# A change to a kernel

A Trainium2 kernel in raw Bass. Each change is traced through the code before it is run; then its result is given, and at the end why.

## The inputs

From the reference program:

~~~python
kernel_name = 'mk_perceiver_d2_seqx_r4_7ed8b7'
~~~

The reference program's inputs, by name, type and shape:

~~~text
x: float32 [16, 64, 256]
ctx_768: float32 [16, 1601, 192]
mask_BxS_bf1: bool [16, 64]
mask_BxS2_bf1: bool [16, 1601]
L0_xattn_Wq: float32 [256, 256]
L0_xattn_bq: float32 [256]
L0_xattn_Wk: float32 [192, 256]
L0_xattn_bk: float32 [256]
L0_xattn_Wv: float32 [192, 256]
L0_xattn_bv: float32 [256]
L0_xattn_Wo: float32 [256, 256]
L0_xattn_bo: float32 [256]
L0_attn_Wh: float32 [256, 256]
L0_attn_bh: float32 [256]
L0_attn_Wq: float32 [256, 256]
L0_attn_bq: float32 [256]
L0_attn_Wk: float32 [256, 256]
L0_attn_bk: float32 [256]
L0_attn_Wv: float32 [256, 256]
L0_attn_bv: float32 [256]
L0_attn_beta: float32 [256]
L0_attn_ln_w: float32 [256]
L0_attn_ln_b: float32 [256]
L0_attn_Wo: float32 [256, 256]
L0_attn_bo: float32 [256]
L0_ffn_gate_w: float32 [16, 256]
L0_ffn_w_gate: float32 [16, 256, 128]
L0_ffn_w_up: float32 [16, 256, 128]
L0_ffn_w_down: float32 [16, 128, 256]
L0_ffn_ws_gate: float32 [256, 128]
L0_ffn_ws_up: float32 [256, 128]
L0_ffn_ws_down: float32 [128, 256]
L1_xattn_Wq: float32 [256, 128]
L1_xattn_Wk: float32 [192, 128]
L1_xattn_Wv: float32 [192, 256]
L1_xattn_W_film_in: float32 [256, 512]
L1_xattn_b_film_in: float32 [512]
L1_xattn_W_film_out: float32 [256, 512]
L1_xattn_b_film_out: float32 [512]
L1_xattn_g_norm_in: float32 [256]
L1_xattn_b_norm_in: float32 [256]
L1_xattn_g_norm_out: float32 [256]
L1_xattn_b_norm_out: float32 [256]
L1_xattn_g_ffn: float32 [256]
L1_xattn_b_ffn: float32 [256]
L1_xattn_W1: float32 [256, 1024]
L1_xattn_b1: float32 [1024]
L1_xattn_W2: float32 [1024, 256]
L1_xattn_b2: float32 [256]
L1_xattn_log_dt: float32 [256]
L1_xattn_A_re: float32 [256, 64]
L1_xattn_A_im: float32 [256, 64]
L1_xattn_C_re: float32 [256, 64]
L1_xattn_C_im: float32 [256, 64]
L1_xattn_D_skip: float32 [256]
L1_xattn_mod_gate: float32 []
L1_attn_q_w: float32 [256, 256]
L1_attn_k_w: float32 [256, 256]
L1_attn_v_w: float32 [256, 256]
L1_attn_w1: float32 [32, 256]
L1_attn_w2: float32 [1024, 32]
L1_attn_conv_w: float32 [1024, 3]
L1_attn_bt_w: float32 [32, 256]
L1_attn_bt_b: float32 [32]
L1_attn_o_w: float32 [256, 512]
L1_attn_omega: float32 [1, 1, 1, 2]
L1_attn_phi: float32 [1, 1, 1, 2]
L1_ffn_gate_w: float32 [256, 8]
L1_ffn_w1: float32 [8, 256, 1024]
L1_ffn_w2: float32 [8, 1024, 256]
~~~

## The kernel

This version passes the check below. Parts that the changes do not touch are left out, as marked.

~~~python
from contextlib import ExitStack
import concourse.bass as bass
from concourse import mybir
ALU = mybir.AluOpType
ACT = mybir.ActivationFunctionType
AX = mybir.AxisListType
F32 = mybir.dt.float32
U32 = mybir.dt.uint32
U8 = mybir.dt.uint8
ds = bass.ds
P = 128
B, T, D = 16, 64, 256
TILES = B * T // P
KD = D // P
C, CH = 192, 96
NK = 1601
KC = -(-NK // P)
# ... lines 18 to 23 left out
class Core:
# ... lines 25 to 27 left out
        self.ident = ctx.enter_context(nc.sbuf_tensor("ident", [P, P], F32))
# ... lines 29 to 32 left out
        self.zero = ctx.enter_context(nc.sbuf_tensor("zero_column", [P, 1], F32))
# ... lines 34 to 37 left out
        for sem, value in waits:
# ... lines 39 to 41 left out
    def sem(self, name):
        return self.ctx.enter_context(self.nc.semaphore(name))
# ... lines 44 to 46 left out
            def sem(name):
                taken.append(stack.enter_context(self.nc.semaphore(name)))
                return taken[-1]
# ... lines 50 to 61 left out
    def __init__(self, sem, eng, base=0):
        self.sem, self.eng, self.base, self.n = sem, eng, base, 0
    def step(self, ins):
        ins.then_inc(self.sem, 1)
        self.n += 1
# ... lines 67 to 70 left out
    def link(self, ins):
        self.step(ins)
        self.wait()
class LayerNorm:
    def __init__(self, core, stack, name, transposed=True, source=None, affine=None):
        self.core, self.name = core, name
        self.source, self.affine = source or core.x, affine
        nc = core.nc
        sb = lambda n, s: stack.enter_context(nc.sbuf_tensor(f"{name}_ln_{n}", s, F32))
        self.stats = sb("stats", [P, TILES, 6])
        self.mv = sb("mean_var", [P, TILES, 2])
# ... lines 82 to 159 left out
def cross_attention(core):
    nc, ins, ps, flat = core.nc, core.ins, core.psum, core.flat
    DH, PAIRS = 16, 8
    with ExitStack() as stack:
        sb = lambda n, s: stack.enter_context(nc.sbuf_tensor(f"xa_{n}", s, F32))
        sem = lambda n: core.sem(f"xa_{n}")
# ... lines 166 to 171 left out
        pair_mask = sb("pair_mask", [P, 2])
# ... lines 173 to 176 left out
        prob = sb("prob", [P, 2, NK])
        probT = sb("probT", [P, KC, P])
# ... lines 179 to 182 left out
        oT = sb("oT", [P, 2, 2, T])
# ... lines 184 to 189 left out
        max_step, max_ready = sem("max_step"), sem("max_ready")
        e_lo, e_hi = sem("exp_lo"), sem("exp_hi")
        t_ps, t_act, t_dve = sem("probs_turned"), sem("probT_by_act"), sem("probT_by_dve")
        pv_done, sum_step, o_ready = sem("pv_done"), sem("sum_step"), sem("o_ready")
        o_turned, oT_ready, y_ps, x_done = sem("o_turned"), sem("oT_ready"), sem("y_in_psum"), sem("x_done")
# ... lines 195 to 387 left out
    nc, ins, ps = core.nc, core.ins, core.psum
    PAIRS = TILES // 2
    with ExitStack() as stack:
        sb = lambda n, s: stack.enter_context(nc.sbuf_tensor(f"la_{n}", s, F32))
        sem = lambda n: core.sem(f"la_{n}")
# ... lines 393 to 396 left out
        gain, bias = sb("gain", [P, D]), sb("bias", [P, D])
# ... lines 398 to 404 left out
        stats, mv, std = sb("stats", [P, 2, 6]), sb("mv", [P, 2, 2]), sb("std", [P, 2])
# ... lines 406 to 411 left out
        step, var_ready, std_ready, gated = sem("vector_step"), sem("var_ready"), sem("std_ready"), sem("gated")
        affine = sem("affine_step")
        turned, gT_ready, y_ps, x_done = sem("gated_turned"), sem("gT_ready"), sem("y_in_psum"), sem("x_done")
# ... lines 415 to 550 left out
def experts_top2(core):
    nc, ins, ps = core.nc, core.ins, core.psum
    E, M, SCALE = 16, 128, 2.5
    with ExitStack() as stack:
        sb = lambda n, s, t=F32: stack.enter_context(nc.sbuf_tensor(f"m2_{n}", s, t))
        sem = lambda n: core.sem(f"m2_{n}")
# ... lines 557 to 561 left out
        top, at = sb("top", [P, TILES, 8]), sb("at", [P, TILES, 8], U32)
# ... lines 563 to 571 left out
        r_ps, r_sb, step, made = sem("router_in_psum"), sem("scores_ready"), sem("route_step"), sem("index_made")
        gu_ps, silu_sb, hid_sb, y_ps, x_done = sem("gate_up_in_psum"), sem("silu_ready"), sem("hidden_ready"), sem("y_in_psum"), sem("x_done")
# ... lines 574 to 693 left out
        self.core = core
# ... lines 695 to 780 left out
        sb = lambda n, s: stack.enter_context(nc.sbuf_tensor(f"powers_{n}", s, F32))
# ... lines 782 to 813 left out
def topk_attention(core, xn, cT, ln):
    nc, ins, ps, flat = core.nc, core.ins, core.psum, core.flat
    H, DH, PAIRS, TOP = 4, 32, 2, 32
    MASKED, TAKEN = 1e30, -3e38
    with ExitStack() as stack:
        sb = lambda n, s, t=F32: stack.enter_context(nc.sbuf_tensor(f"tk_{n}", s, t))
        sem = lambda n: core.sem(f"tk_{n}")
# ... lines 821 to 827 left out
        s, left = sb("scores", [P, 2, NK]), sb("left", [P, 2, NK])
# ... lines 829 to 836 left out
        w_loaded, q_ps, q_sb, qw_ps, qw_sb = sem("weights_loaded"), sem("q_in_psum"), sem("q_ready"), sem("qw_in_psum"), sem("qw_ready")
        tm_ready, fold_ready, qwt_ready, mask_ready = sem("token_mask"), sem("fold_ready"), sem("qw_tile_ready"), sem("mask_ready")
        ctx_loaded = [sem(f"ctx_loaded{i}") for i in range(2)]
        s_ps, s_sb, step, picked, top_ready = sem("scores_in_psum"), sem("scores_ready"), sem("pick_step"), sem("picked"), sem("top_ready")
        c_done, e_done, a_ready, scale_ready = sem("cT_ready"), sem("exp_done"), sem("attn_ready"), sem("scale_ready")
        t_ps, t_sb, c_ps, cs_ready, f_ps, f_sb = sem("attn_turned"), sem("attnT_ready"), sem("c_in_psum"), sem("c_scaled"), sem("c_folded"), sem("folded_ready")
# ... lines 843 to 926 left out
            def weigh(i, h, g):
                n = 4 * i + 2 * h + g
                pe.wait_ge(a_ready, n + 1)
                pe.wait_ge(cs_ready, n)
                pe.wait_ge(f_sb, n)
                for c in (KC - 1, *range(KC - 1)):
                    mm = nc.tensor.transpose(flat[0:width(c), TCOL + c * P:TCOL + (c + 1) * P],
                                             e_all[:, c * P:c * P + width(c)], core.ident[:])
                    if c in (KC - 1, KC - 2):
                        mm.then_inc(t_ps, 1)
                pe.wait_ge(t_sb, 2 * n + 2)
                for c in range(KC):
                    mm = nc.tensor.matmul(flat[:, CCOL:CCOL + C], aT[0:width(c), c, :], ctx[0:width(c), h, c, :],
                                          start=(c == 0), stop=(c == KC - 1))
                mm.then_inc(c_ps, 1)
                pe.wait_ge(cs_ready, n + 1)
                for c in range(2):
                    mm = nc.tensor.matmul(ps[0:CH, 4, c * T:(c + 1) * T], cs[:, c * CH:(c + 1) * CH], fold[:],
                                          start=True, stop=True)
                mm.then_inc(f_ps, 1)
# ... lines 947 to 1031 left out
def filtered_ffn(core, xn, cT, kernel):
    nc, ins, ps = core.nc, core.ins, core.psum
    HID = 1024
    NT = TILES * P
    with ExitStack() as stack:
        sb = lambda n, s: stack.enter_context(nc.sbuf_tensor(f"ff_{n}", s, F32))
        sem = lambda n: core.sem(f"ff_{n}")
# ... lines 1039 to 1042 left out
        gain, bias = sb("gain", [P, D]), sb("bias", [P, D])
# ... lines 1044 to 1048 left out
        step, conv, y_ready = sem("step"), [sem(f"filtered{k}") for k in range(KD)], sem("y_ready")
        y_ps, xt_ready, h_ps, h_sb, f_ps, f_done, affine = sem("y_turned"), sem("xt_ready"), sem("hidden_in_psum"), sem("hidden_ready"), sem("ffn_in_psum"), sem("ffn_added"), sem("affine")
        with ExitStack() as inner:
# ... lines 1052 to 1054 left out
            def _(sp):
                for dst, n in ((params, "params"), (gate, None), (wv, "wv"), (wf, "film"), (film_bias, "film_bias"),
                               (w1, "w1"), (w2, "w2"), (b1, "b1"), (b2, "b2")):
                    src = ins["ff_" + n] if n else ins["ff_gate"].broadcast_to([P, 1])
# ... lines 1059 to 1100 left out
            def _(dve):
# ... lines 1102 to 1113 left out
                batch = lambda a, k: a[:, k, :].rearrange("p (b t) -> p b t", b=B)
# ... lines 1115 to 1146 left out
        with ExitStack() as inner:
# ... lines 1148 to 1173 left out
            def _(act):
                ln.scalar(act)
                g = 0
                for n in range(2):
                    for j in range(HID // P):
                        act.wait_ge(h_ps, g + 1)
                        nc.scalar.activation(hid[:, j, n * 512:(n + 1) * 512], ps[:, 4 + g % 4, :], ACT.Gelu,
                                             bias=b1[:, j:j + 1]).then_inc(h_sb, 1)
# ... lines 1182 to 1188 left out
        with ExitStack() as inner:
# ... lines 1190 to 1195 left out
            def _(dve):
# ... lines 1197 to 1201 left out
                c.link(nc.vector.tensor_tensor(ln.xn[:], ln.xn[:], wide(bias), ALU.add))
                c.link(nc.vector.tensor_tensor(core.x[:], core.x[:], ln.xn[:], ALU.add))
def filtered_cross_attention(core):
    nc = core.nc
    with ExitStack() as stack:
        ln = LayerNorm(core, stack, "tk")
        cT = stack.enter_context(nc.sbuf_tensor("cT", [CH, 2, TILES * P], F32))
        topk_attention(core, ln.xn, cT, ln)
        filtered_ffn(core, ln.xn, cT, core.filter.kernel)
def path_attention(core):
    nc, ins, ps, flat = core.nc, core.ins, core.psum, core.flat
    G, NT = 4, TILES * P
    LEVELS = (2, 4, 8, 16, 32)
    with ExitStack() as stack:
        sb = lambda n, s: stack.enter_context(nc.sbuf_tensor(f"pa_{n}", s, F32))
        sem = lambda n: core.sem(f"pa_{n}")
        w, wb, q, k = (sb(n, [P, G, NT]) for n in ("w", "wb", "q", "k"))
        v2 = sb("v2", [P, B, P])
        wo = sb("wo", [P, KD, 2, D])
        upper, mincl = sb("upper", [P, P]), sb("minus_upper_incl", [P, P])
        same = sb("same_block", [P, P])
# ... lines 1223 to 1228 stand in the diff
        with ExitStack() as inner:
            ln = LayerNorm(core, inner, "pa")
            isb = lambda n, s: inner.enter_context(nc.sbuf_tensor(f"pa_{n}", s, F32))
            w1, w2 = isb("w1", [P, KD, 32]), isb("w2", [32, 2, G, P])
            w32 = isb("w32", [32, NT])
# ... lines 1234 to 1240 left out
            step, p_ps, p_sb = sem("step"), sem("proj_in_psum"), sem("proj_ready")
            l_ps, l_sb, r_ps, r_sb = sem("low_in_psum"), sem("low_ready"), sem("raw_in_psum"), sem("raw_ready")
# ... lines 1243 to 1246 left out
            SLABS = [("k", k), ("q", q), ("beta", wb)]
            @block.sync
            def _(sp):
                for dst, n in ((w1, "w1"), (w2, "w2"), (conv, "conv"), (bb, "beta_bias"), (wv, "wv"), (wo, "wo")):
                    sp.dma_start(dst[:], ins["pa_" + n]).then_inc(w_loaded, 16)
# ... lines 1252 to 1256 left out
            def _(pool):
# ... lines 1258 to 1264 left out
                select(upper[:], [[1, P]], -1, -1, 0.0)
                select(mincl[:], [[1, P]], 0, -1, 0.0)
                select(first[:], [[-1, P]], -1, 1, 0.0)
                for h in range(2):
                    rows = slice(T * h, T * h + T)
                    select(below[rows, :], [[-1, T]], -1, 1, 0.0)
                    select(causal[rows, :], [[-1, T]], 0, 1, -1e30)
# ... lines 1272 to 1275 left out
                same_blocks(2, same[:])
                c.link(g.tensor_tensor(firstT[:], same[:], upper[:], ALU.mult))
                c.link(g.tensor_scalar(firstT[:], firstT[:], -1.0, None, ALU.mult))
                c.link(g.tensor_tensor(first[:], same[:], first[:], ALU.mult))
                c.link(g.tensor_scalar(first[:], first[:], -1.0, None, ALU.mult))
                for n, s in enumerate(LEVELS):
                    m = levelT[:, n, :]
                    same_blocks(2 * s, m)
# ... lines 1284 to 1289 stand in the diff
            def _(pe):
                ln.tensor(pe)
                pe.wait_ge(w_loaded, 6 * 16)
                for n in range(2):
                    pe.wait_ge(ln.xnT_ready, 2 * n + 2)
# ... lines 1295 to 1313 left out
                for g in range(G):
                    if g:
                        pe.wait_ge(r_sb, 4 * g)
                    for a in range(2):
                        for n in range(2):
                            nc.tensor.matmul(ps[:, 2 * a + n, :], w2[:, a, g, :], w32[:, n * 512:(n + 1) * 512],
                                             start=True, stop=True).then_inc(r_ps, 1)
# ... lines 1321 to 1326 left out
                pe.wait_ge(r_sb, 16)
# ... lines 1328 to 1338 left out
            def _(act):
                ln.scalar(act)
                for n in range(2):
                    act.wait_ge(l_ps, n + 1)
                    nc.scalar.activation(w32[:, n * 512:(n + 1) * 512], ps[0:32, 4 + n, :], ACT.Copy).then_inc(l_sb, 1)
                act.wait_ge(w_loaded, 6 * 16)
                m = 0
                for g in range(G):
                    for a in range(2):
                        for n in range(2):
                            act.wait_ge(r_ps, 4 * g + 2 * a + n + 1)
                            act.wait_ge(c_done, 2 * g)
                            nc.scalar.activation(raw[:, a, n * 512:(n + 1) * 512], ps[:, 2 * a + n, :],
                                                 ACT.Copy).then_inc(r_sb, 1)
                    for _ in range(3):
                        kind, dst = SLABS[m // G]
                        for n in range(2):
                            act.wait_ge(p_ps, 2 * m + n + 1)
                            o = dst[:, m % G, n * 512:(n + 1) * 512]
                            if kind == "beta":
                                nc.scalar.activation(o, ps[:, 6 + n, :], ACT.Sigmoid, bias=bb[:, m % G:m % G + 1]).then_inc(p_sb, 1)
                            else:
                                nc.scalar.activation(o, ps[:, 6 + n, :], ACT.Copy).then_inc(p_sb, 1)
                        m += 1
                    act.wait_ge(c_done, 2 * g + 2)
                    nc.scalar.activation(ab[:], ab[:], ACT.Silu, bias=core.zero[:]).then_inc(s_done, 1)
                    for n in range(2):
                        act.wait_ge(n_ps, 2 * g + n + 1)
                        nc.scalar.activation(ab[:, 0, n * 512:(n + 1) * 512], ps[:, 4 + n, :], ACT.Sqrt,
                                             bias=eps[:]).then_inc(n_sb, 1)
                for n in range(4):
                    act.wait_ge(v_ps, n + 1)
                    nc.scalar.activation(v2[:, 4 * n:4 * n + 4, :].rearrange("p b c -> p (b c)"), ps[:, n, :],
                                         ACT.Copy).then_inc(v_sb, 1)
            @block.vector
            def _(dve):
# ... lines 1375 to 1381 left out
                for g in range(G):
                    dve.wait_ge(r_sb, 4 * g + 4)
                    dve.wait_ge(n_used, g)
                    for a in range(2):
                        src, o = by(raw[:, a, :]), by(ab[:, a, :])
                        c.link(v.tensor_scalar(o, src, conv[:, a, g, 2:3], None, ALU.mult))
                        c.link(v.scalar_tensor_tensor(o[:, :, 1:T], src[:, :, 0:T - 1], conv[:, a, g, 1:2], o[:, :, 1:T],
                                                      ALU.mult, ALU.add))
                        v.scalar_tensor_tensor(o[:, :, 2:T], src[:, :, 0:T - 2], conv[:, a, g, 0:1], o[:, :, 2:T],
                                               ALU.mult, ALU.add).then_inc(c_done, 1)
                    dve.wait_ge(s_done, g + 1)
                    wide = lambda a: a.unsqueeze(1).broadcast_to([P, B, T])
# ... lines 1394 to 1396 left out
                    c.link(v.tensor_tensor(wg, wg, ab[:, 1, :], ALU.add))
                    v.tensor_tensor(ab[:, 1, :], wg, wg, ALU.mult).then_inc(sq_done, 1)
                    dve.wait_ge(n_sb, 2 * g + 2)
                    c.link(v.reciprocal(ab[:, 0, :], ab[:, 0, :]))
                    v.tensor_tensor(wg, wg, ab[:, 0, :], ALU.mult).then_inc(n_used, 1)
# ... lines 1402 to 1536 stand in the diff
                        for r in range(2):
                            mm = mmul(ps[:, t, 0:D], oT[:, c, r, t * P:(t + 1) * P],
                                      wo[:, c, r, :], start=(c + r == 0), stop=(c + r == 2))
# ... lines 1540 to 1613 stand in the diff
                                    ALU.add).then_inc(y_done, 1)
def expert_choice(core):
    nc, ins, ps = core.nc, core.ins, core.psum
    E, HID, CAP = 8, 1024, 16
    J, SLOTS = HID // P, B * CAP
    NT, PER = TILES * P, SLOTS // TILES
    with ExitStack() as stack:
        sb = lambda n, s, t=F32: stack.enter_context(nc.sbuf_tensor(f"ec_{n}", s, t))
        sem = lambda n: core.sem(f"ec_{n}")
# ... lines 1623 to 1628 left out
        top = sb("top", [E, B, 8])
# ... lines 1630 to 1638 left out
        made, g_ps, step, shifted, e_done, p_ready = (sem(n) for n in ("made", "scores_in_psum", "step", "shifted", "exp_done", "p_ready"))
        pt_ps, pt_sb, slot_ready, st_ps, hot_ready, weighted = (sem(n) for n in ("p_turned", "pT_ready", "slots_ready", "slots_turned", "hot_ready", "hot_weighted"))
        xin_ps, xin_sb, h_ps, h_sb, y_ps, y_sb = (sem(n) for n in ("xin_in_psum", "xin_ready", "hidden_in_psum", "hidden_ready", "y_in_psum", "y_ready"))
# ... lines 1642 to 1644 left out
        def _(sp):
            def load(e, s):
                sp.dma_start(w1[:, s], ins["ec_w1"][ds(e, 1)].rearrange("a p k n -> p (a k) n")).then_inc(e_loaded[s], 16)
                sp.dma_start(w2[:, s], ins["ec_w2"][ds(e, 1)].rearrange("a p j n -> p (a j) n")).then_inc(e_loaded[s], 16)
# ... lines 1649 to 1651 left out
            with sp.Fori(0, E // 2 - 1) as i:
                for s in range(2):
                    sp.wait_ge(y_ps, 2 * (2 * i + s) + 2)
# ... lines 1655 to 1665 left out
        def _(pe):
            mmul = nc.tensor.matmul
# ... lines 1668 to 1757 left out
        def _(dve):
# ... lines 1759 to 1762 left out
            logits = ps[:, 4, 0:TILES * E].rearrange("p (t e) -> p t e", e=E)
# ... lines 1764 to 1796 left out
        core = Core(nc, ctx, ins)
        start(core)
        core.filter = None
# ... lines 1800 to 1886 left out
def kernel(**inputs):
# ... lines 1888 to 1892 left out
    for name, a in laid_out({k: np.asarray(v) for k, v in inputs.items()}, np).items():
        a = np.ascontiguousarray(a)
        arrays[f"in_{name}"] = a
        ins[name] = nc.dram_tensor(f"in_{name}", a.shape, mybir.dt.from_np(a.dtype), kind="ExternalInput").ap()
# ... lines 1897 to 1901 left out
~~~

## The check

Each version is built for the chip and then run in the instruction-level simulator with its race detector on. The run must end, and the outputs must be finite and agree with the reference within bounds. A version can fail by a data race, a semaphore race, a deadlock, NaN or inf, wrong values, a read of memory that it has not written, or a refusal by the build. The simulator fills memory that was never written with NaN and refuses most reads of bytes that still belong to an earlier tile.

## Change 1, to the kernel above

~~~diff
--- before.py
+++ after.py
@@ -1223,6 +1223,8 @@
         levelT = sb("levelT", [P, len(LEVELS), P])
         first, firstT = sb("minus_first", [P, P]), sb("minus_firstT", [P, P])
         below, causal = sb("below", [P, T]), sb("causal", [P, T])
+        upper_c, first_c, firstT_c, ident_c = (sb(n, [P, T]) for n in
+            ("upper_compact", "minus_first_compact", "minus_firstT_compact", "ident_compact"))
         pair_mask = sb("pair_mask", [P, 2])
         masks, chained = sem("masks"), sem("mask_step")
         proj_done = sem("projected")
@@ -1284,6 +1286,11 @@
                     c.link(g.tensor_tensor(m, m, same[:], ALU.subtract))
                     c.link(g.tensor_tensor(same[:], m, same[:], ALU.add))
                     c.link(g.tensor_tensor(m, m, upper[:], ALU.mult))
+                c.link(g.tensor_tensor(mincl[:], mincl[:], same[:], ALU.mult))
+                for compact, full in ((upper_c, upper), (first_c, first), (firstT_c, firstT), (ident_c, core.ident)):
+                    for h in range(2):
+                        rows = slice(T * h, T * h + T)
+                        c.link(g.tensor_copy(compact[rows, :], full[rows, rows]))
                 same_blocks(16, blocks[:])
                 g.memset(same[:], 0.0).then_inc(masks, 1)
             @block.tensor
@@ -1402,135 +1409,199 @@
                 dve.wait_ge(p_sb, 24)
                 dve.wait_ge(n_used, G)
                 v.scalar_tensor_tensor(wb[:], wb[:], 2.0, w[:], ALU.mult, ALU.mult).then_inc(b_done, 1)
-        mt = sb("mt", [P, G, 4, P])
+        mt = sb("mt", [P, G, 4, T])
         cT = sb("cT", [P, 2, G, 4, P])
-        inv, invT, x = sb("inv", [P, G, 4, P]), sb("invT", [P, G, 4, P]), sb("x", [P, G, 4, P])
+        inv, invT, x = sb("inv", [P, G, 4, T]), sb("invT", [P, G, 4, T]), sb("x", [P, G, 4, T])
+        invT_bd, x_bd = sb("invT_bd", [P, G, 4, 2, T]), sb("x_bd", [P, G, 4, 2, T])
+        moving = sb("moving", [P, 4, G, T])
         wt, wbt, qt = (sb(n, [P, G, 2, T]) for n in ("wt", "wbt", "qt"))
         kt, vt = sb("kt", [P, G, T]), sb("vt", [P, P])
         rhs, sol = sb("rhs", [P, G, 4, T]), sb("sol", [P, G, 4, T])
+        y, z = sb("y", [P, G, 4, T]), sb("z", [P, G, 4, T])
         qwn = sb("qwn", [P, G, 4, P])
         prob = sb("prob", [P, 16, T])
         mx, den = sb("mx", [P, 16]), sb("den", [P, 16])
         probT = sb("probT", [P, 8, P])
         o = sb("o", [P, 16, 16])
         oT = sb("oT", [P, KD, 2, NT])
-        built, mt_ps, m_ps, mt_sb, m_sb, start_sb = (sem(n) for n in ("built", "mt_in_psum", "m_in_psum", "mt_ready", "m_ready", "start_ready"))
-        qw_ps, qw_sb, r_ps, r_sb = (sem(n) for n in ("qw_in_psum", "qw_ready", "rhs_in_psum", "rhs_ready"))
-        level_ready, x_ps, x_sb, t_ps, t_sb = (sem(n) for n in ("level_ready", "x_in_psum", "x_ready", "inv_in_psum", "inv_ready"))
-        sol_ps, sol_sb, log_ps, log_sb = (sem(n) for n in ("sol_in_psum", "sol_ready", "logits_in_psum", "logits_ready"))
-        sm_step, shifted, e_done, den_ready, pt_ps, pt_sb, o_ps, o_sb, ot_ps, ot_sb = (sem(n) for n in
-            ("softmax_step", "shifted", "exp_done", "den_ready", "prob_turned", "probT_ready", "o_in_psum", "o_ready", "o_turned", "oT_ready"))
-        y_ps, y_done, inv_step = sem("y_in_psum"), sem("y_done"), sem("inv_step")
+        zeroed, moving_ready, w_bd, qk_ready, vt_ready = (sem(n) for n in
+            ("zeroed", "moving_ready", "w_block_diagonal", "qk_ready", "vt_ready"))
+        m_ps, m_sb, inv_step, start_sb, bd_start = (sem(n) for n in
+            ("m_in_psum", "m_ready", "inv_step", "start_ready", "bd_start_ready"))
+        qr_ps, qr_sb, level_ready = sem("qw_rhs_in_psum"), sem("qw_rhs_ready"), sem("level_ready")
+        x_ps, x_sb, bd_by_act, t_ps, inv_sb, t_done = (sem(n) for n in
+            ("x_in_psum", "x_ready", "bd_by_act", "inv_in_psum", "inv_ready", "inv_update_done"))
+        first_ps, first_sb, z_ps, z_sb, w_ps, sol_sb = (sem(n) for n in
+            ("first_in_psum", "first_ready", "z_in_psum", "z_ready", "second_in_psum", "sol_ready"))
+        log_ps, log_sb, max_step, shifted, e_done, sum_step, den_ready = (sem(n) for n in
+            ("logits_in_psum", "logits_ready", "max_step", "shifted", "exp_done", "sum_step", "den_ready"))
+        pt_ps, pt_sb, o_ps, o_sb, ot_ps, ot_sb, y_ps, y_done = (sem(n) for n in
+            ("prob_turned", "probT_ready", "o_in_psum", "o_ready", "o_turned", "oT_ready", "y_in_psum", "y_done"))
         NL = len(LEVELS)
+        NI = NL - 1
+        half = (slice(0, T), slice(T, P))
         with ExitStack() as inner:
             block = inner.enter_context(nc.Block())
             four = lambda m: m.unsqueeze(1).broadcast_to([P, 4, m.shape[-1]])
             strip = lambda j: slice(32 * j, 32 * j + 32)
+            pairs = lambda m: m.rearrange("p (r c) -> p r c", r=2).unsqueeze(1).broadcast_to([P, 4, 2, T])
+            both = lambda m: m.unsqueeze(2).broadcast_to([P, 4, 2, T])
+            split = lambda m: m.rearrange("p j (r c) -> p j r c", r=2)
+            lo = lambda n: ps[:, n, 0:4 * T].rearrange("p (j c) -> p j c", j=4)
+            hi = lambda n: ps[:, n, 4 * T:8 * T].rearrange("p (j c) -> p j c", j=4)
             @block.gpsimd
             def _(pool):
                 g_ = nc.gpsimd
-                with pool.Fori(0, B) as b:
-                    pool.wait_ge(log_ps, G * b)
-                    pool.wait_ge(o_ps, b)
+                g_.memset(invT_bd[:], 0.0).then_inc(zeroed, 1)
+                g_.memset(x_bd[:], 0.0).then_inc(zeroed, 1)
+                def batch(b, first):
                     cols = ds(b * T, T)
-                    g_.tensor_copy(kt[:], k[:, :, cols]).then_inc(built, 1)
-                    for dst, src in ((wt, w), (wbt, wb), (qt, q)):
+                    pool.wait_ge(moving_ready, b + 1)
+                    for n, dst in enumerate((wt, wbt)):
                         for r in range(2):
-                            g_.tensor_tensor(dst[:, :, r, :], src[:, :, cols],
+                            g_.tensor_tensor(dst[:, :, r, :], moving[:, n],
                                              pair_mask[:, r:r + 1].unsqueeze(2).broadcast_to([P, G, T]), ALU.mult
-                                             ).then_inc(built, 1)
-                    g_.tensor_copy(vt[:], v2[:, ds(b, 1), :].rearrange("p a c -> p (a c)")).then_inc(built, 1)
+                                             ).then_inc(w_bd, 1)
                     for g in range(G):
-                        pool.wait_ge(m_sb, G * b + g + 1)
-                        g_.tensor_tensor(inv[:, g], inv[:, g], four(core.ident[:]), ALU.add).then_inc(start_sb, 1)
-                        pool.wait_ge(mt_sb, G * b + g + 1)
-                        g_.tensor_tensor(invT[:, g], mt[:, g], four(firstT[:]), ALU.mult).then_inc(inv_step, 1)
-                        g_.tensor_tensor(cT[:, 0, g], mt[:, g], four(levelT[:, 0, :]), ALU.mult).then_inc(level_ready, 1)
+                        pool.wait_ge(m_sb, 2 * (G * b + g + 1))
+                        g_.tensor_tensor(inv[:, g], inv[:, g], four(ident_c[:]), ALU.add)
+                        g_.tensor_tensor(invT[:, g], mt[:, g], four(firstT_c[:]), ALU.mult).then_inc(inv_step, 1)
+                        g_.tensor_tensor(split(cT[:, 0, g]), both(mt[:, g]), pairs(levelT[:, 0, :]), ALU.mult
+                                         ).then_inc(level_ready, 1)
                         pool.wait_ge(inv_step, G * b + g + 1)
-                        g_.tensor_tensor(invT[:, g], invT[:, g], four(core.ident[:]), ALU.add).then_inc(start_sb, 1)
+                        g_.tensor_tensor(invT[:, g], invT[:, g], four(ident_c[:]), ALU.add).then_inc(start_sb, 1)
                     for n in range(1, NL):
                         for g in range(G):
                             if n >= 2:
-                                pool.wait_ge(x_ps, G * (NL * b + n - 2) + g + 1)
-                            g_.tensor_tensor(cT[:, n % 2, g], mt[:, g], four(levelT[:, n, :]), ALU.mult).then_inc(level_ready, 1)
+                                pool.wait_ge(x_ps, G * (NI * b + n - 2) + g + 1)
+                            g_.tensor_tensor(split(cT[:, n % 2, g]), both(mt[:, g]), pairs(levelT[:, n, :]), ALU.mult
+                                             ).then_inc(level_ready, 1)
+                        if n == 1:
+                            if not first:
+                                pool.wait_ge(log_ps, G * b)
+                            for r in range(2):
+                                g_.tensor_tensor(qt[:, :, r, :], q[:, :, cols],
+                                                 pair_mask[:, r:r + 1].unsqueeze(2).broadcast_to([P, G, T]), ALU.mult
+                                                 ).then_inc(qk_ready, 1)
+                            g_.tensor_copy(kt[:], k[:, :, cols]).then_inc(qk_ready, 1)
+                    g_.tensor_copy(vt[:], v2[:, ds(b, 1), :].rearrange("p a c -> p (a c)")).then_inc(vt_ready, 1)
+                batch(0, True)
+                with pool.Fori(1, B) as b:
+                    batch(b, False)
             @block.tensor
             def _(pe):
                 mmul = nc.tensor.matmul
-                with pe.Fori(0, B) as b:
-                    pe.wait_ge(built, 8 * b + 8)
-                    pe.wait_ge(ot_sb, KD * b)
-                    def strips(bank, cols, left, right, done, free=None):
-                        for g in range(G):
-                            for j in range(4):
-                                if free and g == 0:
-                                    pe.wait_ge(free, G * b + j + 1)
-                                r = right[strip(j), g]
-                                mm = mmul(ps[:, bank + j, g * cols:(g + 1) * cols],
-                                          left[strip(j), g, :, :].rearrange("p a t -> p (a t)"), r, start=True, stop=True)
-                                if g == G - 1:
-                                    mm.then_inc(done, 1)
-                    strips(0, P, wt, wbt, mt_ps)
-                    strips(4, P, wbt, wt, m_ps)
-                    strips(0, P, wt, qt, qw_ps, mt_sb)
-                    strips(4, T, wbt, kt, r_ps, m_sb)
-                    for n in range(NL):
-                        last = n == NL - 1
-                        for g in range(G):
-                            pe.wait_ge(level_ready, G * (NL * b + n) + g + 1)
-                            if n == 0:
-                                pe.wait_ge(qw_sb, G * b + g + 1)
-                                pe.wait_ge(start_sb, 2 * (G * b + g + 1))
-                            else:
-                                pe.wait_ge(t_sb, (2 * NL - 1) * G * b + 2 * (G * (n - 1) + g + 1))
-                            for j in range(4):
-                                mm = mmul(ps[:, g, j * P:(j + 1) * P], cT[:, n % 2, g, j, :], inv[:, g, j, :],
-                                          start=True, stop=True)
-                            mm.then_inc(x_ps, 1)
-                        for g in range(G):
-                            c = 4 + 2 * (g % 2)
-                            pe.wait_ge(x_sb, G * (NL * b + n) + g + 1)
-                            if n == 0 and g < 2:
-                                pe.wait_ge(r_sb, G * b + G)
-                            elif g >= 2:
-                                pe.wait_ge(t_sb, (2 * NL - 1) * G * b + 2 * G * n + (g - 1) * (1 if last else 2))
-                            if not last:
-                                for j in range(4):
-                                    mm = mmul(ps[:, c, j * P:(j + 1) * P], invT[:, g, j, :], x[:, g, j, :], start=True, stop=True)
-                                mm.then_inc(t_ps, 1)
-                            for j in range(4):
-                                mm = mmul(ps[:, c + 1, j * P:(j + 1) * P], x[:, g, j, :], invT[:, g, j, :], start=True, stop=True)
-                            mm.then_inc(t_ps, 1)
-                    done = (2 * NL - 1) * G
+                def strips(at, left, right, done=None):
                     for g in range(G):
-                        pe.wait_ge(t_sb, done * b + 2 * G * (NL - 1) + g + 1)
                         for j in range(4):
-                            mm = mmul(ps[:, g, j * T:(j + 1) * T], invT[:, g, j, :],
-                                      rhs[:, g, j, :], start=True, stop=True)
-                        mm.then_inc(sol_ps, 1)
+                            mm = mmul(ps[:, j, at + g * T:at + (g + 1) * T],
+                                      left[strip(j), g, :, :].rearrange("p a t -> p (a t)"), moving[strip(j), right, g, :],
+                                      start=True, stop=True)
+                            if g == G - 1 and done:
+                                mm.then_inc(done, 1)
+                def logits(b):
+                    pe.wait_ge(qk_ready, 3 * b + 3)
+                    pe.wait_ge(sol_sb, G * b + G)
                     for g in range(G):
-                        pe.wait_ge(sol_sb, G * b + g + 1)
                         for j in range(4):
                             at = ps[:, 4 + g, j * T:(j + 1) * T]
                             mmul(at, qt[strip(g), j, :, :].rearrange("p a t -> p (a t)"), kt[strip(g), j, :], start=True, stop=False)
                             mm = mmul(at, qwn[:, g, j, :], sol[:, g, j, :], start=False, stop=True)
                         mm.then_inc(log_ps, 1)
+                def turn_probs(b):
                     pe.wait_ge(e_done, b + 1)
                     for c in range(8):
-                        mm = nc.tensor.transpose(ps[:, 2 + c // 4, (c % 4) * P:(c % 4 + 1) * P],
+                        mm = nc.tensor.transpose(ps[:, 6 + c // 4, (c % 4) * P:(c % 4 + 1) * P],
                                                  prob[:, 2 * c:2 * c + 2, :].rearrange("p a j -> p (a j)"), core.ident[:])
                         if c % 4 == 3:
                             mm.then_inc(pt_ps, 1)
+                def weigh(b):
+                    pe.wait_ge(pt_sb, 2 * b + 2)
+                    pe.wait_ge(vt_ready, b + 1)
                     for c in range(8):
-                        pe.wait_ge(pt_sb, 2 * b + c // 4 + 1)
                         for e in range(2):
-                            mm = mmul(ps[:, 4 * (1 - e), c * 16:(c + 1) * 16], probT[T * e:T * e + T, c, :],
+                            mm = mmul(ps[:, 6 + e, c * 16:(c + 1) * 16], probT[T * e:T * e + T, c, :],
                                       vt[T * e:T * e + T, c * 16:(c + 1) * 16], start=True, stop=True)
                     mm.then_inc(o_ps, 1)
+                def turn_out(b):
                     pe.wait_ge(o_sb, 2 * b + 2)
                     for c in range(KD):
-                        mm = nc.tensor.transpose(ps[:, 5, c * P:(c + 1) * P],
+                        mm = nc.tensor.transpose(ps[:, 6, c * P:(c + 1) * P],
                                                  o[:, 8 * c:8 * c + 8, :].rearrange("p a j -> p (a j)"), core.ident[:])
                     mm.then_inc(ot_ps, 1)
+                def batch(b, first):
+                    pe.wait_ge(moving_ready, b + 1)
+                    pe.wait_ge(w_bd, 4 * b + 4)
+                    strips(0, wt, 1)
+                    strips(4 * T, wbt, 0, m_ps)
+                    if not first:
+                        logits(b - 1)
+                    pe.wait_ge(m_sb, 2 * (G * b + G))
+                    strips(0, wt, 2)
+                    strips(4 * T, wbt, 3, qr_ps)
+                    for n in range(NI):
+                        for g in range(G):
+                            pe.wait_ge(level_ready, G * (NL * b + n) + g + 1)
+                            if n == 0:
+                                pe.wait_ge(qr_sb, 2 * (G * b + g + 1))
+                                pe.wait_ge(start_sb, G * b + g + 1)
+                            else:
+                                pe.wait_ge(inv_sb, (NI - 1) * G * b + G * (n - 1) + g + 1)
+                            for j in range(4):
+                                mm = mmul(ps[:, g, j * T:(j + 1) * T], cT[:, n % 2, g, j, :], inv[:, g, j, :],
+                                          start=True, stop=True)
+                            mm.then_inc(x_ps, 1)
+                        for g in range(G):
+                            c, s = 4 + g % 2, G * (NI * b + n) + g
+                            pe.wait_ge(x_sb, s + 1)
+                            pe.wait_ge(bd_by_act, s + 1)
+                            if n == 0:
+                                pe.wait_ge(bd_start, G * b + g + 1)
+                                if not first and g == 0:
+                                    pe.wait_ge(log_sb, G * b)
+                            if n or g >= 2:
+                                pe.wait_ge(t_done, s - 1)
+                            if n < NI - 1:
+                                for j in range(4):
+                                    mmul(ps[:, c, j * T:(j + 1) * T], invT_bd[:, g, j].rearrange("p a t -> p (a t)"),
+                                         x[:, g, j, :], start=True, stop=True)
+                            for j in range(4):
+                                mm = mmul(ps[:, c, (4 + j) * T:(5 + j) * T], x_bd[:, g, j].rearrange("p a t -> p (a t)"),
+                                          invT[:, g, j, :], start=True, stop=True)
+                            mm.then_inc(t_ps, 1)
+                        if not first:
+                            (turn_probs, weigh, turn_out, lambda _: None)[n](b - 1)
+                    for g in range(G):
+                        pe.wait_ge(t_done, G * (NI * b + NI - 1) + g + 1)
+                        for j in range(4):
+                            mm = mmul(ps[:, g, j * T:(j + 1) * T], invT_bd[:, g, j].rearrange("p a t -> p (a t)"),
+                                      rhs[:, g, j, :], start=True, stop=True)
+                        mm.then_inc(first_ps, 1)
+                    for g in range(G):
+                        pe.wait_ge(level_ready, G * (NL * b + NL - 1) + g + 1)
+                        pe.wait_ge(first_sb, G * b + g + 1)
+                        for j in range(4):
+                            mm = mmul(ps[:, g, (4 + j) * T:(5 + j) * T], cT[:, (NL - 1) % 2, g, j, :], y[:, g, j, :],
+                                      start=True, stop=True)
+                        mm.then_inc(z_ps, 1)
+                    if not first:
+                        pe.wait_ge(ot_sb, KD * b)
+                    for g in range(G):
+                        pe.wait_ge(z_sb, G * b + g + 1)
+                        if g >= 2:
+                            pe.wait_ge(sol_sb, G * b + g - 1)
+                        for j in range(4):
+                            mm = mmul(ps[:, 4 + g % 2, j * T:(j + 1) * T], invT_bd[:, g, j].rearrange("p a t -> p (a t)"),
+                                      z[:, g, j, :], start=True, stop=True)
+                        mm.then_inc(w_ps, 1)
+                pe.wait_ge(zeroed, 2)
+                batch(0, True)
+                with pe.Fori(1, B) as b:
+                    batch(b, False)
+                logits(B - 1)
+                turn_probs(B - 1)
+                weigh(B - 1)
+                turn_out(B - 1)
                 pe.wait_ge(ot_sb, KD * B)
                 for t in range(TILES):
                     for c in range(KD):
@@ -1540,74 +1611,125 @@
                     mm.then_inc(y_ps, 1)
             @block.scalar
             def _(act):
-                with act.Fori(0, B) as b:
-                    for n in range(NL):
-                        for g in range(G):
-                            m = G * (NL * b + n) + g
-                            act.wait_ge(x_ps, m + 1)
-                            if n:
-                                act.wait_ge(t_ps, (2 * NL - 1) * G * b + 2 * (G * (n - 1) + g + 1))
-                            nc.scalar.activation(x[:, g].rearrange("p j c -> p (j c)"), ps[:, g, :], ACT.Copy).then_inc(x_sb, 1)
-                    for g in range(G):
-                        act.wait_ge(sol_ps, G * b + g + 1)
-                        nc.scalar.activation(sol[:, g].rearrange("p j c -> p (j c)"),
-                                             ps[:, g, 0:4 * T], ACT.Copy).then_inc(sol_sb, 1)
+                a = nc.scalar
+                flatter = lambda m: m.rearrange("p j c -> p (j c)")
+                def move(b):
+                    for n, src in enumerate((w, wb, q, k)):
+                        mv = a.activation(moving[:, n], src[:, :, ds(b * T, T)], ACT.Copy)
+                    mv.then_inc(moving_ready, 1)
+                def exponentials(b):
                     act.wait_ge(shifted, b + 1)
-                    nc.scalar.activation(prob[:], prob[:], ACT.Exp, bias=core.zero[:]).then_inc(e_done, 1)
+                    a.activation(prob[:], prob[:], ACT.Exp, bias=core.zero[:]).then_inc(e_done, 1)
+                def probs_turned(b):
                     for c in range(2):
                         act.wait_ge(pt_ps, 2 * b + c + 1)
-                        nc.scalar.activation(probT[:, 4 * c:4 * c + 4, :].rearrange("p a j -> p (a j)"), ps[:, 2 + c, :],
-                                             ACT.Copy).then_inc(pt_sb, 1)
+                        a.activation(flatter(probT[:, 4 * c:4 * c + 4, :]), ps[:, 6 + c, :], ACT.Copy).then_inc(pt_sb, 1)
+                def out_turned(b):
                     act.wait_ge(ot_ps, b + 1)
                     for c in range(KD):
-                        nc.scalar.activation(oT[:, c, :, ds(b * T, T)],
-                                             ps[:, 5, c * P:(c + 1) * P].rearrange("p (r i) -> p r i", r=2),
-                                             ACT.Copy).then_inc(ot_sb, 1)
+                        a.activation(oT[:, c, :, ds(b * T, T)],
+                                     ps[:, 6, c * P:(c + 1) * P].rearrange("p (r i) -> p r i", r=2),
+                                     ACT.Copy).then_inc(ot_sb, 1)
+                def batch(b, first, last):
+                    for n in range(NI):
+                        for g in range(G):
+                            if n == 0:
+                                act.wait_ge(start_sb, G * b + g + 1)
+                            else:
+                                act.wait_ge(t_done, G * (NI * b + n - 1) + g + 1)
+                            a.activation(invT_bd[half[1], g, :, 1, :], invT[half[1], g], ACT.Copy).then_inc(bd_by_act, 1)
+                            act.wait_ge(x_ps, G * (NI * b + n) + g + 1)
+                            if n < NI - 1:
+                                a.activation(flatter(x[:, g]), ps[:, g, 0:4 * T], ACT.Copy)
+                            for r in range(2):
+                                mv = a.activation(x_bd[half[r], g, :, r, :], lo(g)[half[r]], ACT.Copy)
+                            mv.then_inc(x_sb, 1)
+                        if n == 1 and not last:
+                            act.wait_ge(qr_ps, G * b + G)
+                            move(b + 1)
+                        if not first and n < 2:
+                            (exponentials, probs_turned)[n](b - 1)
+                    if not first:
+                        out_turned(b - 1)
+                    for g in range(G):
+                        act.wait_ge(first_ps, G * b + g + 1)
+                        a.activation(flatter(y[:, g]), ps[:, g, 0:4 * T], ACT.Copy).then_inc(first_sb, 1)
+                    for g in range(G):
+                        act.wait_ge(z_ps, G * b + g + 1)
+                        a.activation(flatter(z[:, g]), ps[:, g, 4 * T:8 * T], ACT.Copy).then_inc(z_sb, 1)
+                move(0)
+                act.wait_ge(zeroed, 2)
+                batch(0, True, False)
+                with act.Fori(1, B - 1) as b:
+                    batch(b, False, False)
+                batch(B - 1, False, True)
+                exponentials(B - 1)
+                probs_turned(B - 1)
+                out_turned(B - 1)
             @block.vector
             def _(dve):
                 v = nc.vector
-                bank = lambda n: ps[:, n, :].rearrange("p (j c) -> p j c", j=4)
-                with dve.Fori(0, B) as b:
-                    for g in range(G):
-                        dve.wait_ge(mt_ps, G * b + g + 1)
-                        v.tensor_tensor(mt[:, g], bank(g), four(upper[:]), ALU.mult).then_inc(mt_sb, 1)
-                        dve.wait_ge(m_ps, G * b + g + 1)
-                        v.tensor_tensor(inv[:, g], bank(4 + g), four(first[:]), ALU.mult).then_inc(m_sb, 1)
-                    for g in range(G):
-                        dve.wait_ge(qw_ps, G * b + g + 1)
-                        v.tensor_tensor(qwn[:, g], bank(g), four(mincl[:]), ALU.mult).then_inc(qw_sb, 1)
-                        dve.wait_ge(r_ps, G * b + g + 1)
-                        v.tensor_tensor(rhs[:, g], ps[:, 4 + g, 0:4 * T].rearrange("p (j c) -> p j c", j=4), four(below[:]),
-                                        ALU.mult).then_inc(r_sb, 1)
-                    for n in range(NL):
-                        for g in range(G):
-                            c = 4 + 2 * (g % 2)
-                            at = (2 * NL - 1) * G * b + 2 * G * n
-                            if n < NL - 1:
-                                dve.wait_ge(t_ps, at + 2 * g + 1)
-                                v.tensor_tensor(inv[:, g], inv[:, g], bank(c), ALU.subtract).then_inc(t_sb, 1)
-                                dve.wait_ge(t_ps, at + 2 * g + 2)
-                            else:
-                                dve.wait_ge(t_ps, at + g + 1)
-                            v.tensor_tensor(invT[:, g], invT[:, g], bank(c + 1), ALU.subtract).then_inc(t_sb, 1)
-                    dve.wait_ge(pt_ps, 2 * b)
+                def log_out(b):
                     for g in range(G):
                         dve.wait_ge(log_ps, G * b + g + 1)
-                        v.scalar_tensor_tensor(prob[:, 4 * g:4 * g + 4, :], ps[:, 4 + g, 0:4 * T].rearrange("p (h j) -> p h j", h=4),
-                                               0.25, four(causal[:]), ALU.mult, ALU.add).then_inc(sm_step, 1)
-                    dve.wait_ge(sm_step, 6 * b + 4)
-                    v.tensor_reduce(mx[:], prob[:], AX.X, ALU.max).then_inc(sm_step, 1)
-                    dve.wait_ge(sm_step, 6 * b + 5)
+                        v.scalar_tensor_tensor(prob[:, 4 * g:4 * g + 4, :], lo(4 + g), 0.25, four(causal[:]),
+                                               ALU.mult, ALU.add).then_inc(log_sb, 1)
+                def shift(b):
+                    dve.wait_ge(log_sb, G * b + G)
+                    v.tensor_reduce(mx[:], prob[:], AX.X, ALU.max).then_inc(max_step, 1)
+                    dve.wait_ge(max_step, b + 1)
                     v.tensor_tensor(prob[:], prob[:], mx[:].unsqueeze(2).broadcast_to([P, 16, T]), ALU.subtract).then_inc(shifted, 1)
+                def sums(b):
                     dve.wait_ge(e_done, b + 1)
-                    v.tensor_reduce(den[:], prob[:], AX.X, ALU.add).then_inc(sm_step, 1)
-                    dve.wait_ge(sm_step, 6 * b + 6)
+                    v.tensor_reduce(den[:], prob[:], AX.X, ALU.add).then_inc(sum_step, 1)
+                    dve.wait_ge(sum_step, b + 1)
                     v.reciprocal(den[:], den[:]).then_inc(den_ready, 1)
+                def divide(b):
                     dve.wait_ge(den_ready, b + 1)
                     dve.wait_ge(o_ps, b + 1)
                     for e in range(2):
-                        v.tensor_tensor(o[:, e::2, :], ps[:, 4 * (1 - e), 0:P].rearrange("p (h c) -> p h c", h=8),
+                        v.tensor_tensor(o[:, e::2, :], ps[:, 6 + e, 0:P].rearrange("p (h c) -> p h c", h=8),
                                         den[:, e::2].unsqueeze(2).broadcast_to([P, 8, 16]), ALU.mult).then_inc(o_sb, 1)
+                def batch(b, first):
+                    for g in range(G):
+                        dve.wait_ge(m_ps, G * b + g + 1)
+                        v.tensor_tensor(mt[:, g], lo(g), four(upper_c[:]), ALU.mult).then_inc(m_sb, 1)
+                        v.tensor_tensor(inv[:, g], hi(g), four(first_c[:]), ALU.mult).then_inc(m_sb, 1)
+                    if not first:
+                        log_out(b - 1)
+                    for g in range(G):
+                        dve.wait_ge(qr_ps, G * b + g + 1)
+                        v.tensor_tensor(split(qwn[:, g]), both(lo(g)), pairs(mincl[:]), ALU.mult).then_inc(qr_sb, 1)
+                        v.tensor_tensor(rhs[:, g], hi(g), four(below[:]), ALU.mult).then_inc(qr_sb, 1)
+                    if not first:
+                        shift(b - 1)
+                    for g in range(G):
+                        dve.wait_ge(start_sb, G * b + g + 1)
+                        v.tensor_copy(invT_bd[half[0], g, :, 0, :], invT[half[0], g]).then_inc(bd_start, 1)
+                    for n in range(NI):
+                        for g in range(G):
+                            c = 4 + g % 2
+                            dve.wait_ge(t_ps, G * (NI * b + n) + g + 1)
+                            if n < NI - 1:
+                                v.tensor_tensor(inv[:, g], inv[:, g], lo(c), ALU.subtract).then_inc(inv_sb, 1)
+                                v.tensor_tensor(invT[:, g], invT[:, g], hi(c), ALU.subtract)
+                            else:
+                                v.tensor_tensor(invT_bd[half[1], g, :, 1, :], invT_bd[half[1], g, :, 1, :], hi(c)[half[1]],
+                                                ALU.subtract)
+                            v.tensor_tensor(invT_bd[half[0], g, :, 0, :], invT_bd[half[0], g, :, 0, :], hi(c)[half[0]],
+                                            ALU.subtract).then_inc(t_done, 1)
+                        if not first and n in (0, 2):
+                            (sums if n == 0 else divide)(b - 1)
+                    for g in range(G):
+                        dve.wait_ge(first_sb, G * b + g + 1)
+                        dve.wait_ge(w_ps, G * b + g + 1)
+                        v.tensor_tensor(sol[:, g], y[:, g], lo(4 + g % 2), ALU.subtract).then_inc(sol_sb, 1)
+                dve.wait_ge(zeroed, 2)
+                batch(0, True)
+                with dve.Fori(1, B) as b:
+                    batch(b, False)
+                for step in (log_out, shift, sums, divide):
+                    step(B - 1)
                 for t in range(TILES):
                     dve.wait_ge(y_ps, t + 1)
                     v.tensor_tensor(core.x[:, t, :], ps[:, t, 0:D], core.x[:, t, :],
~~~

### Trace

1. The hunks, in order.
 - Hunk 1 adds `upper_c, first_c, firstT_c, ident_c`, each `[P, T]`.
 - Hunk 2, on GpSimd, multiplies `mincl` by `same` and copies the diagonal blocks into the compact masks.
 - Hunk 3 makes `mt, inv, invT, x` compact. It adds `invT_bd, x_bd, moving, y, z`, renames the semaphores and sets `NI = 4`. It rewrites the Pool and PE streams so that batch b-1's softmax runs inside batch b.
 - Hunk 4 rewrites ACT and DVE. Banks 0-3 hold products, 4-5 updates and logits, 6-7 logits, probs and outputs.

2. Masks. After the loop `same(2s) = m + same` with s = 32 last, `same` marks 64-blocks. `mincl * same` is therefore block diagonal, which the doubled `qwn` write needs, since `both(lo(g))` repeats each value in both halves. `levelT` is a difference of `same_blocks` up to 64, so `cT` off-block is zero too. `full[rows, rows]` at h = 1 reads rows and columns 64..127 into rows 64..127, and `ident_c` has a 1 at column p mod 64. Each copy is linked, and the later `masks` increment follows.

3. Algebra. `strips` uses a masked `wt` of 128 columns and an unmasked `moving` slice of 64. The mask on one side already isolates a head, so the output is compact. The indices 1, 0, 2, 3 select wb, w, q, k, which are the old operands. For level n, `cT`ᵀ·inv gives C·inv. `invT_bd` against x gives inv·C·inv, and `x_bd` against invT gives its transpose. The last level becomes y = D·rhs, z = C·y, sol = y − D·z, equal to (D − D·C·D)·rhs.

4. Space, per partition.
 - Outer: w, wb, q, k 64 KiB; v2 8; wo 4; masks and compacts about 6.5; together 82.5.
 - Inner: mt 4; cT 16; inv, invT, x 12; the bd pair 16; moving 4; wt, wbt, qt 6; kt, vt 1.5; rhs, sol 8; y, z 8; qwn 8; prob, probT 8; o 1; oT 16; together 108.5.
 - With x 8 and ident 0.5 this is about 199.6 KiB against about 208 usable. The rest of `Core` is left out, so no complete total can be formed. Named semaphores for this stage grow by 8; the full count is also left out.

5. Do the unincremented writes reach their readers? Pool's `inv + ident_c` carries no increment, but `start_sb` sits on a later Pool instruction. The Trainium skill's GPSIMD page says an instruction completes only when all eight cores are done, and each core takes its share in order, so `inv` has landed. The page's warning about partitions from another core does not bite, since all these operands keep their partitions. The `invT` add rereads `invT` behind `inv_step`. On DVE, `invT` minus `hi(c)` is followed by the `t_done` instruction. On ACT, `x` and the first `x_bd` half precede the one with `x_sb`. Both are strict FIFO queues, and the increments are on completion of a later engine instruction.

6. Same-engine rereads on DVE. `inv` at n = 1 reads what DVE wrote at n = 0. Between them PE waits `inv_sb` (12b+g+1) before `x_ps`, and DVE waits the later `t_ps`. `invT` and `invT_bd` half 0 at n = 1 were finished by `t_done`; ACT waits it, raises `bd_by_act`, PE waits that, then raises `t_ps`. At n = 0 `bd_start` plays this part. At n = 3 DVE subtracts from half 1, which ACT copied before `bd_by_act` 16b+12+g+1. Both halves are covered.

7. Block-diagonal zeros. `invT_bd` is written only at (half 0, r = 0) and (half 1, r = 1), `x_bd` likewise. The rest comes from the Pool memsets, and PE, ACT and DVE each execute `wait_ge(zeroed, 2)` before touching them. ACT's `move(0)` before its wait touches only `moving`.

8. Banks 0-3. For b = 0 DVE reads bank g after `m_ps` g+1, raised on that bank's last strip product. PE's second strips wait `m_sb` 8. x at n = 0 waits `qr_sb` 2(g+1), after both DVE reads. At n = 1 `inv_sb` implies ACT's `x_sb` read. The first product waits `t_done` 13..16, z waits `first_sb`, and the next batch's strips follow all four `z_sb`. Row tile j always owns bank j during strips, so no two row tiles share a bank.

9. Banks 4-5. s = 2 waits `t_done` 1, s = 3 waits 2, s = 4 (n = 1, g = 0) waits 3, and s = 15 waits 14: each releases the use two earlier. At b = 1, n = 0 the previous contents are logits, released by `log_sb` 4. The w product waited for all t updates through 16b+16, and g = 2 then waits `sol_sb` 4b+1. `logits(b-1)` waits `sol_sb` 4b.

10. Banks 6-7. Turned probabilities wait `e_done`, which follows all logits reads. `weigh` waits `pt_sb` 2b+2, both ACT reads. `turn_out` waits `o_sb`, both DVE reads. `ot_sb` KD·b is waited before w, hence before the next logits. `weigh` writes the products of rows 0-63 into bank 6 and those of rows 64-127 into 7, separate banks. The single `o_ps` is sound because MATMULs complete in program order (TensorE page).

11. Could Pool overwrite `vt` while `weigh(b-1)` reads it? There is no direct wait. At level 4 Pool waits `x_ps` G(4b+2)+g+1, raised by x at n = 2. PE runs `weigh(b-1)` after n = 1, before that x, so the read is over. For `qt` and `kt` the wait is `log_ps` 4b.

12. Other reuse. `moving` is rewritten after `qr_ps` 4b+4, the last strips, and Pool's read of it precedes by `w_bd`. `wt` waits through `moving_ready`. `cT[0]` gets level 2 after x of level 0, and level 4 after x of level 2; level 0 of the next batch follows `m_sb`, after z. `mt` is rewritten after PE saw the level-4 `level_ready`. `qwn` is rewritten after `log_out`. `y` and `sol` are released by `sol_sb`.

13. Can the interleave cycle at b = 1? DVE does log_out and shift before its n = 0 updates; PE's n = 0 updates need only `log_sb`. ACT finishes n = 0, then exp; PE turns; DVE sums. ACT n = 1, move(2), probs_turned; PE weigh after n = 1; DVE divide after n = 2; PE turn_out after n = 2; ACT out_turned after n = 3, before y. Every producer precedes. At b = 15 `last` skips the move, and the tails run in matching order on all engines. The y products wait `ot_sb` 32.

14. Operand rules. The `cT` and `qwn` products have free dims 4, 2, 64: three dims, matching the three-3-D-pattern layout if the partition is counted apart. Pool operands are all SBUF, and DVE takes one PSUM input. The half-1 slices all start at partition 64. PSUM writes by DVE or ACT do not occur.

15. Forecast. No fault was met. The riskiest access is Pool's `vt` copy under `weigh(b-1)`, closed by the `x_ps` wait at n = 4. The residue is unseen allocation or semaphore totals and the builder's view of the 4-D operands. The version should pass.

Verdict before the run: it passes the check (chance of passing: 86 in 100).

### Result

The version passed the check.

## Why change 1 passed

A near version failed with a data race:

~~~text
RaceCondition: Single-core race (core 0)
WRITE(pa_qt) without proper synchronization with prior op READ(pa_qt) which is PE instruction #7057, but this WRITE is only synchronized with PE instructions through #7056.
Prior Instruction I-6310 :  PE Matmult wait:S[pa_sol_ready]>=R[PE_tmp_6307] out=[dt.float32@psum_set+2048:[[4096, 128], [1, 64]]] in=[dt.float32@pa_kt_set:[[256, 32], [1, 64]], dt.float32@pa_qt_set:[[512, 32], [1, 128]]] start_tensor_calc=True stop_tensor_calc=False tile_size=(32, 128) tile_position=(0, 0) 
[cut]
~~~

From that version to this one:

~~~diff
--- before.py
+++ after.py
@@ -1455,5 +1455,5 @@
                 g_.memset(invT_bd[:], 0.0).then_inc(zeroed, 1)
                 g_.memset(x_bd[:], 0.0).then_inc(zeroed, 1)
-                def batch(b):
+                def batch(b, first):
                     cols = ds(b * T, T)
                     pool.wait_ge(moving_ready, b + 1)
@@ -1478,4 +1478,6 @@
                                              ).then_inc(level_ready, 1)
                         if n == 1:
+                            if not first:
+                                pool.wait_ge(log_ps, G * b)
                             for r in range(2):
                                 g_.tensor_tensor(qt[:, :, r, :], q[:, :, cols],
@@ -1484,7 +1486,7 @@
                             g_.tensor_copy(kt[:], k[:, :, cols]).then_inc(qk_ready, 1)
                     g_.tensor_copy(vt[:], v2[:, ds(b, 1), :].rearrange("p a c -> p (a c)")).then_inc(vt_ready, 1)
-                batch(0)
+                batch(0, True)
                 with pool.Fori(1, B) as b:
-                    batch(b)
+                    batch(b, False)
             @block.tensor
             def _(pe):
~~~

The easiest place to break is the reuse of `qt` and `kt`. They are single buffers, and logits for batch b-1 now run inside batch b, so Pool can prepare batch b before PE has read batch b-1.

Pool's other waits before the `qt` write are `moving_ready`, `m_sb` and `inv_step`. The furthest of these on PE is `m_sb`, which DVE raises after `m_ps`. PE issues those `strips` just before `logits(b - 1)`, and the `x_ps` wait starts only at n = 2. None of them covers the logits reads.

`pool.wait_ge(log_ps, G * b)` does. `logits(b - 1)` brings `log_ps` to 4b, and each increment sits on the last matmul of its group.

The near version lacked that line, and its message names the result: WRITE(pa_qt) against PE #7057, ordered only through #7056. #7057 waits on `pa_sol_ready`, uses tile position (0, 0) and writes psum element 2048. With 4096 elements per partition that is bank 4, the first `qt` product of `logits` (g = 0, j = 0). #7056 is likely the last matmul of the `strips` call that raises `m_ps`.

The deciding rule comes from the message and the code: where no drain or barrier comes between, one engine's rewrite of a buffer that another engine reads needs a wait reaching the last reader.

On a chip. No chip run of this version is shown, and a pass in the simulator leaves that open.

The trace in hindsight. The forecast was right. The end of step 11 decided it with "For `qt` and `kt` the wait is `log_ps` 4b", though it gave that one clause and step 15 ranked the `vt` copy as riskiest.

Step 12 is false in "`y` and `sol` are released by `sol_sb`" as regards `sol`: `sol_sb` marks it ready. Its readers are the logits matmuls, so `log_ps` releases it, through DVE's `dve.wait_ge(log_ps, G * b + g + 1)` in `log_out`. For `y` the words hold.

Step 13 is false in "PE's n = 0 updates need only `log_sb`". They also wait for `x_sb`, `bd_by_act` and `bd_start`, and DVE raises `bd_start` for batch b only after `shift(b - 1)`. No cycle follows, because `shift` waits only for DVE's own `log_sb` and `max_step`.

The SBUF sums (82.5 and 108.5 KiB) and the growth of 8 semaphores recount correctly. The result settles the open doubts about totals and 4-D operands for the build; the totals rested on left-out lines.

To carry over. When a consumer is moved a batch later in a software pipeline, check for each single buffer that its next writer waits on the moved reader's completion, and not only on work issued just before it.
